# A change to a kernel

A Trainium2 kernel in Tile for eight cores. Each change is traced through the code before it is run; then its result is given, and at the end why.

## The inputs

From the reference program:

~~~python
kernel_name = 'mk_seq_preln_d1_jaxref_r4_cf9b87'
~~~

The reference program's inputs, by name, type and shape, before any split over the cores:

~~~text
L0_attn_input_tensor: bfloat16 [4, 1024, 256]
L0_attn_ln_gamma: bfloat16 [256]
L0_attn_ln_beta: bfloat16 [256]
L0_attn_W_in: bfloat16 [256, 1160]
L0_attn_b_in: bfloat16 [1160]
L0_attn_A_log: bfloat16 [8]
L0_attn_D_skip: bfloat16 [8]
L0_attn_dt_bias: bfloat16 [8]
L0_attn_W_out: bfloat16 [512, 256]
L0_attn_b_out: bfloat16 [256]
L0_ffn_Wr: bfloat16 [8, 256]
L0_ffn_br: bfloat16 [8]
L0_ffn_Wl1: bfloat16 [8, 256, 1024]
L0_ffn_bl1: bfloat16 [8, 1024]
L0_ffn_Wl2: bfloat16 [8, 512, 256]
L0_ffn_bl2: bfloat16 [8, 256]
L0_ffn_biases_N: bfloat16 [8]
~~~

## The kernel

This version passes the check below. Parts that the changes do not touch are left out, as marked.

~~~python
import concourse.bass as bass
from concourse import mybir
from concourse.libnrt import PhysicalAddress
from concourse.replica_groups import get_dma_mask_from_physical, logical_to_physical_core_id
F32 = mybir.dt.float32
BF = mybir.dt.bfloat16
ACT = mybir.ActivationFunctionType
OP = mybir.AluOpType
EPS = 1e-5
CAP = 64
NT = 4
SCHED = """
xs_of 3; bt_copy; fb_copy; tri_a 2; tri_a 1; dec_copy; pdec_copy 1; xw_of 0; xw_of 1; dtx_p 1; exchange;
dtx_p 0; pdec_copy 3; hp_dec 1; ct_mm; ct_copy; st_mm 0; d_mm 2 0; l_exp 2 0; d_mm 1 1; l_exp 1 1;
d_mm 1 0; l_exp 1 0; d_mm 2 1; l_exp 2 1; d_mm 3 0; gram_mm 0; gram_mask 0; m_v 0; h_copy; hb_p 1; dtx_p 2;
st_dec_p 1; bo_swap; dtx_p 3; pdec_copy 2; base_p 0; base_p 1; xw_of 2; d_mm 3 1; l_exp 3 1; l_exp 3 0;
z_mm 0; z_act 0; in_mm 0; ti 0 0; m_v 1; ti 0 1; z_mm 1; z_act 1; in_mm 1; ti 1 0; loads; ti 1 1; y_mm 0;
yo_mm 0; y_gate 0; y_mm 1; yo_mm 1; y_gate 1; t_mm 0; yt_copy 0; gram_mm 2; gram_mask 2; m_v 2; t_mm 1;
yt_copy 1; o_mm 0; x_add 0; bn 0; aggr 0; o_mm 1; x_add 1; rs_add 0; bn 1; aggr 1; rs_add 1; rs_pow 0;
rs_pow 1; hp_dec 2; n2_of 0; z_mm 3; st_mm 1; v_mm; v_copy; n2_of 1; st_add 1; st_dec_p 2; hp_dec 3;
hb_p 2; base_p 3; z_mm 2; tr_mm 0; nt_s 0; tr_mm 1; nt_s 1; z_act 2; top_mm 0; top_max 0; top_mk 0;
top_sc 0; st_mm 2; rank_mm 0; top_mm 1; top_max 1; rank_pos 0; top_mk 1; slots 0; g_ms 0; g_th 0; y_mm 2;
rank_mm 1; rank_pos 1; slots 1; top_sc 1; g_ew 0; st_add 2; spin1; ga_mm 0 1; xg_s 0 1; ga_mm 0 0;
xg_s 0 0; in_mm 2; ti 2 1; ti 2 0; g_gw 0; hb_v 3; pw 0; base_p 2; ga_mm 1 1; xg_s 1 1; ga_mm 1 0; yo_mm 2;
xg_s 1 0; y_gate 2; in_mm 3; ti 3 1; g_ms 1; ti 3 0; m_v 3; up 0 0 0; sa 0 0 2; z_act 3; g_th 1; sa 0 0 0;
g_ew 1; g_gw 1; pw 1; pt_zero; t_mm 2; yt_copy 2; up 0 1 0; sa 0 1 2; pt_mm 0; pt_copy 0; up 0 0 1;
hT 0 0 0; hT 0 0 2; y_mm 3; up 0 1 1; hT 0 1 2; up 0 3 0; up 0 2 0; sa 0 2 0; sa 0 1 0; sa 0 2 2; sa 0 3 0;
hT 0 1 0; pt_mm 1; down 0 0; yo_mm 3; ys 0 0; pt_copy 1; o_mm 2; x_add 2; y_gate 3; bn 2; up 0 4 0;
sa 0 4 2; sa 0 3 2; sa 0 4 0; up 0 3 1; gt_mm 0; gt_copy 0; up 0 2 1; hT 0 2 2; aggr 2; up 0 4 1; hT 0 4 2;
rs_add 2; hT 0 3 0; hT 0 2 0; rs_pow 2; n2_of 2; hT 0 4 0; hT 0 3 2; down 0 1; ys 0 1; t_mm 3; yt_copy 3;
up 0 5 1; up 0 5 0; sa 0 5 2; sa 0 5 0; scat 0 0; tr_mm 2; nt_v 2; o_mm 3; x_add 3; bn 3; down 0 2; ys 0 2;
top_mm 2; top_max 2; aggr 3; top_mk 2; rs_add 3; top_sc 2; hT 0 5 0; rs_pow 3; down 0 4; ys 0 4; up 0 6 0;
sa 0 6 0; rank_mm 2; rank_pos 2; n2_of 3; g_ms 2; slots 2; hT 0 5 2; g_th 2; up 0 7 1; down 0 3; ys 0 3;
tr_mm 3; nt_s 3; sa 0 6 2; up 0 6 1; hT 0 6 0; ga_mm 2 0; xg_s 2 0; top_mm 3; top_max 3; top_mk 3;
top_sc 3; hT 0 6 2; ga_mm 2 1; scat 0 1; xg_s 2 1; up 0 7 0; sa 0 7 0; rank_mm 3; rank_pos 3; g_ms 3;
slots 3; g_ew 2; down 0 5; ys 0 5; g_th 3; down 0 6; scat 0 2; ys 0 6; sa 0 7 2; ga_mm 3 1; xg_v 3 1;
hT 0 7 0; cnt_mm; scat 0 3; cnt_copy; g_ew 3; g_gw 2; hT 0 7 2; g_gw 3; pw 2; ga_mm 3 0; scat 0 4;
scat 0 5; scat 0 6; xg_s 3 0; up 1 0 0; sa 1 0 2; sa 1 0 0; up 1 0 1; hT 1 0 2; cnt_max; hT 1 0 0;
down 0 7; ys 0 7; up 1 1 0; gt_mm 1; gt_copy 1; pt_mm 2; scat 0 7; pt_copy 2; x2 0; up 1 1 1; down 1 0;
ys 1 0; sa 1 1 0; sa 1 1 2; hT 1 1 0; hT 1 1 2; overflow; pw 3; send 0; up 1 4 0; up 1 3 0; sa 1 3 2;
up 1 2 0; sa 1 2 2; sa 1 3 0; sa 1 2 0; sa 1 4 2; up 1 2 1; hT 1 2 2; up 1 3 1; hT 1 3 0; hT 1 2 0;
hT 1 3 2; up 1 6 0; up 1 5 0; sa 1 5 0; sa 1 5 2; sa 1 6 2; sa 1 4 0; up 1 5 1; hT 1 5 0; pt_mm 3;
down 1 2; ys 1 2; pt_copy 3; up 1 7 0; sa 1 7 0; up 1 6 1; up 1 4 1; hT 1 4 2; hT 1 5 2; hT 1 4 0;
hT 1 6 2; up 1 7 1; down 1 3; ys 1 3; down 1 1; ys 1 1; sa 1 7 2; sa 1 6 0; hT 1 7 2; hT 1 6 0; hT 1 7 0;
scat 1 0; down 1 4; scat 1 1; scat 1 2; ys 1 4; down 1 5; scat 1 3; ys 1 5; down 1 6; ys 1 6; down 1 7;
scat 1 4; scat 1 5; scat 1 6; ys 1 7; scat 1 7; x2 1; send 1"""
ORDERED = {mybir.EngineType.PE, mybir.EngineType.Activation, mybir.EngineType.DVE, mybir.EngineType.Pool}
def input_shard_spec():
    return {"L0_attn_input_tensor": (("core_a", "core_b"), "hbm", None)}
def kernel(tc, ins, outs):
    nc = tc.nc
    V, S, G, PE = nc.vector, nc.scalar, nc.gpsimd, nc.tensor
    out = outs[0]
    x = ins["L0_attn_input_tensor"]
    W_in, W_out = ins["L0_attn_W_in"], ins["L0_attn_W_out"]
    Wl1, Wl2 = ins["L0_ffn_Wl1"], ins["L0_ffn_Wl2"]
    with (
        tc.sbuf_pool(name="const", bufs=1) as cp,
        tc.sbuf_pool(name="work", bufs=2) as wp,
        tc.psum_pool(name="ps", bufs=1) as pp,
    ):
        def ps_t():
            return pp.tile([128, 1024], BF, tag="pt", name="pt", bufs=2)
        def ps_m(shape=(128, 512)):
            return pp.tile(list(shape), F32, tag="mm", name="mm", bufs=6)
        x_sb = cp.tile([128, NT, 256], BF, name="x_sb")
# ... lines 67 to 69 left out
        w_in = cp.tile([128, 2, 1160], BF, name="w_in")
        w_inv = W_in[:, :].rearrange("(k p) n -> p k n", p=128)
        nc.scalar.dma_start(out=w_in[:, :, 512:1160], in_=w_inv[:, :, 512:1160])
        vec = cp.tile([4, 128], BF, name="vec")
        nc.sync.dma_start(out=vec[0:2, :], in_=ins["L0_attn_ln_gamma"][:].rearrange("(k p) -> k p", p=128))
        nc.sync.dma_start(out=vec[2:4, :], in_=ins["L0_attn_ln_beta"][:].rearrange("(k p) -> k p", p=128))
        srow = cp.tile([1, 32], BF, name="srow")
        nc.sync.dma_start(out=srow[:, 0:8], in_=ins["L0_attn_A_log"][:].unsqueeze(0))
        nc.sync.dma_start(out=srow[:, 8:16], in_=ins["L0_attn_D_skip"][:].unsqueeze(0))
        hp = cp.tile([128, 256], BF, name="hp")
        V.memset(hp[:], 0.0)
        PT = cp.tile([128, 2, 2, 8, 128], BF, name="PT")
        PTv = PT[:].rearrange("p h i (q r) t -> p (h i q) r t", r=2)
        G.memset(PTv[64:128, :, 0, :], 0.0)
        ones = cp.tile([128, 512], BF, name="ones")
        V.memset(ones[:], 1.0)
        o128 = ones[:, 0:128]
        mhalf = cp.tile([128, 4], F32, name="mhalf")
        V.memset(mhalf[:], -0.5)
        one1 = cp.tile([128, 1], F32, name="one1")
        V.memset(one1[:], 0.0)
        brow = cp.tile([128, 1160], BF, name="brow")
        V.memset(brow[:], 0.0)
        nc.sync.dma_start(out=brow[0:1, :], in_=ins["L0_attn_b_in"][:].unsqueeze(0))
        nc.sync.dma_start(out=brow[1:2, 1152:1160], in_=ins["L0_attn_dt_bias"][:].unsqueeze(0))
        w_cc = cp.tile([128, 2, 128], BF, name="w_cc")
        b_cc = cp.tile([128, 128], BF, name="b_cc")
        V.memset(b_cc[:], 0.0)
        for g in range(2):
            nc.sync.dma_start(out=w_cc[:, :, g * 64 : (g + 1) * 64], in_=w_inv[:, :, 1088:1152])
            nc.sync.dma_start(out=b_cc[0:1, g * 64 : (g + 1) * 64], in_=ins["L0_attn_b_in"][1088:1152].unsqueeze(0))
        nc.sync.dma_start(out=w_in[:, :, 0:512], in_=w_inv[:, :, 0:512])
        w_out = cp.tile([128, 4, 256], BF, name="w_out")
        nc.sync.dma_start(out=w_out[:], in_=W_out[:, :].rearrange("(k p) n -> p k n", p=128))
        bl2 = cp.tile([8, 256], BF, name="bl2")
        nc.sync.dma_start(out=bl2[:], in_=ins["L0_ffn_bl2"][:, :])
        bl2s = cp.tile([8, 256], BF, name="bl2s")
        def swapped(t):
            return [t[e ^ 1 : (e ^ 1) + 1, :] for e in range(8)]
        for e, row in enumerate(swapped(ins["L0_ffn_bl2"])):
            nc.sync.dma_start(out=bl2s[e : e + 1, :], in_=row)
        wl1 = cp.tile([128, 8, 2, 1024], BF, name="wl1")
        wl2 = cp.tile([128, 8, 4, 256], BF, name="wl2")
        def load_experts(q, part):
            if part & 1:
                nc.sync.dma_start(
                    out=wl1[:, 2 * q : 2 * q + 2, :, :],
                    in_=Wl1[2 * q : 2 * q + 2, :, :].rearrange("e (k p) n -> p e k n", p=128),
                )
            if part & 2:
                nc.sync.dma_start(
                    out=wl2[:, 2 * q : 2 * q + 2, :, :],
                    in_=Wl2[2 * q : 2 * q + 2, :, :].rearrange("e (k p) n -> p e k n", p=128),
                )
        vec2 = cp.tile([64, 128], BF, name="vec2")
        wr = cp.tile([16, 256], BF, name="wr")
        bo = cp.tile([128, 288], BF, name="bo")
        V.memset(bo[:], 0.0)
        nc.sync.dma_start(out=bo[0:1, 0:256], in_=ins["L0_attn_b_out"][:].unsqueeze(0))
        nc.sync.dma_start(out=bo[0:1, 256:264], in_=ins["L0_ffn_br"][:].unsqueeze(0))
        nc.sync.dma_start(out=bo[0:1, 264:272], in_=ins["L0_ffn_br"][:].unsqueeze(0))
        nc.sync.dma_start(out=bo[1:2, 264:272], in_=ins["L0_ffn_biases_N"][:].unsqueeze(0))
        nc.sync.dma_start(out=wr[0:8, :], in_=ins["L0_ffn_Wr"][:, :])
        for e, row in enumerate(swapped(ins["L0_ffn_Wr"])):
# ... lines 134 to 136 left out
        ident = cp.tile([128, 128], BF, name="ident")
        triU = cp.tile([128, 128], BF, name="triU")
        triS = cp.tile([128, 128], BF, name="triS")
        m1 = cp.tile([128, 128], BF, name="m1")
        triX = cp.tile([128, 128, 8], BF, name="triX")
        iotaX = cp.tile([128, 8, 64], BF, name="iotaX")
        st = cp.tile([128, NT, 6], F32, name="st")
        mv = cp.tile([128, NT, 2], F32, name="mv")
        rv = cp.tile([128, NT], F32, name="rv")
        u = cp.tile([128, NT, 256], BF, name="u")
        nT = cp.tile([128, 2, 512], BF, name="nT")
        vcol = cp.tile([128, 4], F32, name="vcol")
        bc = cp.tile([128, 16], F32, name="bc")
        eA = cp.tile([128, 8], F32, name="eA")
        D_bc = cp.tile([128, 8], BF, name="D_bc")
        dmy = cp.tile([128, 1], F32, name="dmy")
        dt = cp.tile([128, NT, 8], F32, name="dt")
        a = cp.tile([128, NT, 8], BF, name="a")
        ecs = cp.tile([128, 152], F32, name="ecs")
        dtw = cp.tile([128, 2, NT, 8], F32, name="dtw")
        xwF = cp.tile([128, NT, 8, 64], BF, name="xwF")
        DI = cp.tile([128, 8, 128], BF, name="DI")
        xs = cp.tile([128, NT, 8, 64], BF, name="xs")
        xw = cp.tile([128, 3, 8, 64], BF, name="xw")
        dtx = cp.tile([128, NT, 8, 64], BF, name="dtx")
        Bt = cp.tile([128, NT, 64], BF, name="Bt")
        BT = cp.tile([64, 512], BF, name="BT")
        CT = cp.tile([128, 512], BF, name="CT")
        dec = cp.tile([128, NT, 4], F32, name="dec")
        pdec = cp.tile([128, NT, 4], F32, name="pdec")
        H = cp.tile([128, 3, 256], F32, name="H")
        hb = cp.tile([128, NT, 256], BF, name="hb")
        Fb = cp.tile([128, 256], BF, name="Fb")
        aU = cp.tile([128, NT, 128, 8], BF, name="aU")
        M = cp.tile([128, NT, 8, 128], BF, name="M")
        sz = cp.tile([128, NT, 512], BF, name="sz")
        r1 = cp.tile([128, NT], F32, name="r1")
        nm1 = cp.tile([128, NT], F32, name="nm1")
        base = cp.tile([128, NT, 256], F32, name="base")
        vcol2 = cp.tile([128, 64], F32, name="vcol2")
        wrT = cp.tile([128, 2, 2, 16], BF, name="wrT")
        x1 = cp.tile([128, NT, 256], F32, name="x1")
        n2 = cp.tile([128, NT, 256], BF, name="n2")
        ga = [[cp.tile([128, 4, 512], BF, name=f"ga{hf}{j}") for j in range(2)] for hf in range(2)]
        def x2_of(c):
            return ga[c // 2][0][:, 0, c % 2 * 256 : c % 2 * 256 + 256]
        s2 = cp.tile([128, NT, 6], F32, name="s2")
        m2 = cp.tile([128, NT, 2], F32, name="m2")
        def spin(n, w=512):
            pw = ps_m()
            for _ in range(n):
                PE.matmul(pw[:, 0:w], lhsT=o128, rhs=ones[:, 0:w], start=True, stop=True)
        def spin_in(t, n):
            for _ in range(n):
                PE.matmul(t[:, 0:512], lhsT=o128, rhs=ones[:], start=True, stop=True)
        def tok(k, c):
            return nT[:, k, c * 128 : (c + 1) * 128]
        def proj(dst, c, lo, hi):
            PE.matmul(dst, lhsT=tok(0, c), rhs=w_in[:, 0, lo:hi], start=True, stop=False)
            PE.matmul(dst, lhsT=tok(1, c), rhs=w_in[:, 1, lo:hi], start=False, stop=False)
            PE.matmul(dst, lhsT=o128, rhs=brow[:, lo:hi], start=False, stop=True)
        def rows(t):
            return t.rearrange("p h d -> p (h d)")
        def route(logical, target):
            src, dst = logical_to_physical_core_id(logical), logical_to_physical_core_id(target)
            return PhysicalAddress.from_phys(dst), get_dma_mask_from_physical(src, dst)
# ... lines 203 to 206 left out
        ):
# ... lines 208 to 214 left out
            for c in range(NT):
                V.bn_stats(out=st[:, c, :], in_=x_sb[:, c, :])
                if c % 2:
# ... lines 218 to 220 left out
                    V.tensor_scalar(out=rv[:, hs], in0=mv[:, hs, 1], scalar1=1.0 + EPS, scalar2=EPS * EPS,
                                    op0=OP.mult, op1=OP.add)
                    G.tensor_tensor(out=rv[:, hs], in0=rv[:, hs], in1=mhalf[:, 0:2], op=OP.pow)
            spin(6)
# ... lines 225 to 229 left out
            V.tensor_copy(out=bc[:], in_=pb[:, 0:16])
            V.tensor_copy(out=D_bc[:], in_=pb[:, 8:16])
            V.tensor_scalar(out=r1[:], in0=mv[:, :, 1], scalar1=EPS, scalar2=None, op0=OP.add)
            S.activation(out=eA[:], in_=bc[:, 0:8], func=ACT.Exp)
            S.activation(out=dmy[:], in_=eA[:, 0:1], func=ACT.Softplus)
            G.tensor_copy(out=triX[:], in_=triU[:].unsqueeze(2).to_broadcast([128, 128, 8]))
            G.tensor_tensor(out=DI[:], in0=ident[:].unsqueeze(1).to_broadcast([128, 8, 128]),
                            in1=D_bc[:].unsqueeze(2).to_broadcast([128, 8, 128]), op=OP.mult)
            G.affine_select(out=triS[:], in_=o128, compare_op=OP.is_gt, fill=0.0, base=0,
# ... lines 239 to 259 left out
            def x_proj(c):
                px[c] = ps_m()
                proj(px[c][:], c, 512, 1024)
# ... lines 263 to 287 left out
            def ec(b, c):
                return ecs[:, 32 * b + 8 * c : 32 * b + 8 * c + 8]
            def a_tri(q, c):
                q.tensor_tensor(out=aU[:, c], in0=triX[:], in1=a[:, c, :].unsqueeze(1).to_broadcast([128, 128, 8]),
                                op=OP.mult)
# ... lines 293 to 296 left out
            def d_mats(c):
                Ls[c] = wp.tile([128, 8, 128], BF, name="L", bufs=4)
                for g in range(2):
                    pD = ps_m()
                    PE.matmul(pD[:], lhsT=m1[:], rhs=aU[:, c, 64 * g : 64 * g + 64, :].rearrange("p t h -> p (t h)"),
                              start=True, stop=True)
                    S.activation(out=Ls[c][:, :, 64 * g : 64 * g + 64], in_=pD[:].rearrange("p (t h) -> p h t", h=8),
                                 func=ACT.Exp)
# ... lines 305 to 310 left out
            def xw_final(c):
                V.tensor_tensor(out=xwF[:, c], in0=px[c][:].rearrange("p (h d) -> p h d", h=8),
                                in1=dtw[:, 0, c, :].unsqueeze(2).to_broadcast([128, 8, 64]), op=OP.mult)
            def xs_copy(c):
                S.copy(out=rows(xs[:, c]), in_=px[c][:])
            def xw_chunk(c):
                G.tensor_tensor(out=xw[:, c], in0=xs[:, c],
                                in1=dtw[:, 1, c, :].unsqueeze(2).to_broadcast([128, 8, 64]), op=OP.mult)
            def dtx_of(c):
                G.tensor_tensor(out=dtx[:, c], in0=xs[:, c],
                                in1=dt[:, c, :].unsqueeze(2).to_broadcast([128, 8, 64]), op=OP.mult)
# ... lines 322 to 330 left out
            def final_state(c):
                for g in range(2):
                    PE.matmul(pF[64 * g : 64 * g + 64, 0:256], lhsT=Bt[:, c, :],
                              rhs=rows(xwF[:, c, 4 * g : 4 * g + 4, :]), start=(c == 0), stop=(c == 3))
# ... lines 335 to 342 left out
            rs = cp.tile([128, NT], F32, name="rs")
            n2T = cp.tile([128, NT, 2, 128], BF, name="n2T")
            mx = cp.tile([128, NT, 8], F32, name="mx")
            mk = cp.tile([128, NT, 8], BF, name="mk")
            sc = cp.tile([128, NT, 8], F32, name="sc")
            pos = cp.tile([128, NT, 8], BF, name="pos")
            ms = cp.tile([128, NT, 8], F32, name="ms")
            sS = cp.tile([128, NT], F32, name="sS")
            th = cp.tile([128, NT, 8], F32, name="th")
            gw = cp.tile([128, NT, 8], BF, name="gw")
            P = cp.tile([128, NT, 8, 64], BF, name="P")
            gT = cp.tile([8, 2, 2, 128], BF, name="gT")
            cnt = cp.tile([1, 32], F32, name="cnt")
            top = cp.tile([1, 8], F32, name="top")
            over = cp.tile([1, 1], mybir.dt.int32, name="over")
            ps_of, sb_of = {}, {}
            def pm(key):
                ps_of[key] = ps_m()
                return ps_of[key]
            def p_t(key):
                ps_of[key] = ps_t()
                return ps_of[key]
            def sb(key, shape, bufs, dt_=BF):
                sb_of[key] = wp.tile(shape, dt_, name=key[0], bufs=bufs)
                return sb_of[key]
            def h4(t):
                return t.rearrange("p (h d) -> p h d", h=4)
            def h8(t):
                return t.rearrange("p (h d) -> p h d", h=8)
            F = {}
            def piece(f):
                F[f.__name__] = f
                return f
            @piece
            def fb_copy():
                S.copy(out=Fb[:], in_=pF[:, 0:256])
            @piece
            def bt_copy():
                S.copy(out=BT[:], in_=pB[0:64, :])
            @piece
            def dec_copy():
                for g in range(2):
                    ps = slice(64 * g, 64 * g + 64)
                    V.tensor_copy(out=dec[ps], in_=ecs[ps, 64:96].rearrange("p (c h) -> p c h", h=8)[:, :, 4 * g : 4 * g + 4])
            @piece
            def pdec_copy(c):
                for g in range(2):
                    ps = slice(64 * g, 64 * g + 64)
                    G.tensor_copy(out=pdec[ps, c], in_=ecs[ps, 120 + 8 * c + 4 * g : 124 + 8 * c + 4 * g])
            @piece
            def tri_a(c):
                a_tri(V, c)
            @piece
            def loads():
                V.tensor_copy(out=wl1[0:1, 2:8:2, 0, 0:1], in_=Fb[0:1, 0:3].unsqueeze(2))
                V.tensor_copy(out=wl2[0:1, 0:8:2, 0, 0:1], in_=Fb[0:1, 0:4].unsqueeze(2))
                load_experts(0, 2)
                for q in (1, 2, 3):
                    load_experts(q, 3)
            @piece
            def exchange():
                for arm in tc.SwitchCoreId([mybir.EngineType.Pool], n=128):
                    if arm.logical % 2:
                        cc.wait_inc(cc.sems[4], route(arm.logical - 1, arm.logical)[1].bit_count(), acquire=[hp[:]])
                    else:
                        pa, mask = route(arm.logical, arm.logical + 1)
                        cc.remote_dma(hp[:], Fb[:], remote_sem=cc.sems[4], pid=pa.pnc, routing_id=pa.rid,
                                      dma_engine_mask=mask)
            @piece
            def ct_mm():
                p = pm("ct")
                for k in range(2):
                    PE.matmul(p[:], lhsT=w_cc[:, k, :], rhs=nT[:, k, :], start=(k == 0), stop=False)
                PE.matmul(p[:], lhsT=b_cc[:], rhs=ones[:], start=False, stop=True)
            @piece
            def ct_copy():
                S.copy(out=CT[:], in_=ps_of["ct"][:])
            @piece
            def xs_of(c):
                xs_copy(c)
            @piece
            def xw_of(c):
                xw_chunk(c)
            @piece
            def dtx_p(c):
                dtx_of(c)
            @piece
            def d_mm(c, g):
                PE.matmul(pm(("d", c, g))[:], lhsT=m1[:],
                          rhs=aU[:, c, 64 * g : 64 * g + 64, :].rearrange("p t h -> p (t h)"), start=True, stop=True)
            @piece
            def l_exp(c, g):
                if c not in Ls:
                    Ls[c] = wp.tile([128, 8, 128], BF, name="L", bufs=4)
                S.activation(out=Ls[c][:, :, 64 * g : 64 * g + 64],
                             in_=ps_of["d", c, g][:].rearrange("p (t h) -> p h t", h=8), func=ACT.Exp)
            @piece
            def base_a(c):
                S.activation(out=base[:, c, :], in_=x_sb[:, c, :], func=ACT.Identity, scale=r1[:, c : c + 1],
                             bias=nm1[:, c : c + 1])
            @piece
            def base_p(c):
                G.tensor_scalar(out=base[:, c, :], in0=x_sb[:, c, :], scalar1=r1[:, c : c + 1],
                                scalar2=nm1[:, c : c + 1], op0=OP.mult, op1=OP.add)
            @piece
            def z_mm(c):
                proj(pm(("z", c))[:], c, 0, 512)
            @piece
            def z_act(c):
                S.activation(out=sz[:, c, :], in_=ps_of["z", c][:], func=ACT.Silu)
            @piece
            def gram_mm(c):
                p = pm(("g", c))
                for j in range(2):
                    cs = slice((c + j) * 128, (c + j + 1) * 128)
                    PE.matmul(p[:, j * 128 : j * 128 + 128], lhsT=BT[:, cs], rhs=CT[0:64, cs], start=(j == 0),
                              stop=(j == 1))
            @piece
            def gram_mask(c):
                g2 = sb(("Gm", c), [128, 2, 128], 2)
                V.tensor_tensor(out=g2[:], in0=ps_of["g", c][:, 0:256].rearrange("p (j t) -> p j t", j=2),
                                in1=triU[:].unsqueeze(1).to_broadcast([128, 2, 128]), op=OP.mult)
            def m_mul(q, c):
                q.tensor_tensor(out=M[:, c, :, :], in0=Ls[c][:],
                                in1=sb_of["Gm", c // 2 * 2][:, c % 2, :].unsqueeze(1).to_broadcast([128, 8, 128]), op=OP.mult)
            @piece
            def m_v(c):
                m_mul(V, c)
            @piece
            def m_p(c):
                m_mul(G, c)
            @piece
            def st_mm(c):
                p = pm(("s", c))
                for g in range(2):
                    PE.matmul(p[64 * g : 64 * g + 64, 0:256], lhsT=Bt[:, c, :],
                              rhs=rows(xw[:, c, 4 * g : 4 * g + 4, :]), start=True, stop=True)
            @piece
            def h_copy():
                V.tensor_copy(out=H[:, 0, :], in_=ps_of["s", 0][:, 0:256])
            def st_dec(q, c):
                q.tensor_tensor(out=sb(("hd", c), [128, 4, 64], 3, F32)[:], in0=h4(H[:, c - 1, :]),
                                in1=dec[:, c, :].unsqueeze(2).to_broadcast([128, 4, 64]), op=OP.mult)
            @piece
            def st_dec_v(c):
                st_dec(V, c)
            @piece
            def st_dec_p(c):
                st_dec(G, c)
            @piece
            def st_add(c):
                V.tensor_tensor(out=H[:, c, :], in0=rows(sb_of["hd", c][:]), in1=ps_of["s", c][:, 0:256], op=OP.add)
            @piece
            def hp_dec(c):
                G.tensor_tensor(out=sb(("ht", c), [128, 4, 64], 3, F32)[:], in0=h4(hp[:]),
                                in1=pdec[:, c, :].unsqueeze(2).to_broadcast([128, 4, 64]), op=OP.mult)
            def make_hb(q, c):
                q.tensor_tensor(out=hb[:, c, :], in0=rows(sb_of["ht", c][:]), in1=H[:, c - 1, :], op=OP.add)
            @piece
            def hb_v(c):
                make_hb(V, c)
            @piece
            def hb_p(c):
                make_hb(G, c)
            @piece
            def in_mm(c):
                cs = slice(c * 128, (c + 1) * 128)
                for g in range(2):
                    ps = slice(64 * g, 64 * g + 64)
                    st_in = hb[ps, c, :] if c else hp[ps, :]
                    PE.matmul(pm(("i", c, g))[:, 0:256], lhsT=CT[ps, cs], rhs=st_in, start=True, stop=True)
            @piece
            def ti(c, g):
                if ("ti", c) not in sb_of:
                    sb(("ti", c), [128, 8, 64], 4)
                V.tensor_tensor(out=sb_of["ti", c][:, 4 * g : 4 * g + 4, :], in0=h4(ps_of["i", c, g][:, 0:256]),
                                in1=ec(0, c)[:, 4 * g : 4 * g + 4].unsqueeze(2).to_broadcast([128, 4, 64]), op=OP.mult)
            @piece
            def y_mm(c):
                p = pm(("y", c))
                for h in range(8):
                    PE.matmul(p[:, h * 64 : (h + 1) * 64], lhsT=DI[:, h, :], rhs=xs[:, c, h, :], start=(h == 0), stop=False)
                for h in range(8):
                    PE.matmul(p[:, h * 64 : (h + 1) * 64], lhsT=M[:, c, h, :], rhs=dtx[:, c, h, :], start=False, stop=False)
            @piece
            def yo_mm(c):
                PE.matmul(ps_of["y", c][:], lhsT=ident[:], rhs=rows(sb_of["ti", c][:]), start=False, stop=True)
            @piece
            def y_gate(c):
                V.tensor_tensor(out=sb(("yg", c), [128, 512], 4)[:], in0=ps_of["y", c][:], in1=sz[:, c, :], op=OP.mult)
            @piece
            def t_mm(c):
                p = p_t(("t", c))
                for k in range(4):
                    PE.transpose(p[:, k * 128 : (k + 1) * 128], sb_of["yg", c][:, k * 128 : (k + 1) * 128], ident[:])
            @piece
            def yt_copy(c):
                S.copy(out=rows(sb(("yT", c), [128, 4, 128], 4)[:]), in_=ps_of["t", c][:, 0:512])
            @piece
            def o_mm(c):
                p = pm(("o", c))
                for k in range(4):
                    PE.matmul(p[:, 0:256], lhsT=sb_of["yT", c][:, k, :], rhs=w_out[:, k, :], start=(k == 0), stop=False)
                PE.matmul(p[:, 0:256], lhsT=o128, rhs=bo[:, 0:256], start=False, stop=True)
            @piece
            def x_add(c):
                V.tensor_tensor(out=x1[:, c, :], in0=ps_of["o", c][:, 0:256], in1=base[:, c, :], op=OP.add)
            @piece
            def bn(c):
                V.bn_stats(out=s2[:, c, :], in_=x1[:, c, :])
            @piece
            def aggr(c):
                V.bn_aggr(out=m2[:, c, :], in_=s2[:, c, :])
            @piece
            def rs_add(c):
                V.tensor_scalar(out=rs[:, c : c + 1], in0=m2[:, c, 1:2], scalar1=EPS, scalar2=None, op0=OP.add)
            @piece
            def rs_pow(c):
                G.tensor_tensor(out=rs[:, c : c + 1], in0=rs[:, c : c + 1], in1=mhalf[:, 0:1], op=OP.pow)
            @piece
            def n2_of(c):
                V.tensor_scalar(out=n2[:, c, :], in0=x1[:, c, :], scalar1=m2[:, c, 0:1], scalar2=rs[:, c : c + 1],
                                op0=OP.subtract, op1=OP.mult)
            @piece
            def v_mm():
                p = p_t("v")
                PE.transpose(p[:, 0:64], vec2[:, :], ident[0:64, 0:64])
                for k in range(2):
                    PE.transpose(p[:, 64 + k * 16 : 80 + k * 16], wr[:, k * 128 : (k + 1) * 128], ident[0:16, 0:16])
            @piece
            def v_copy():
                p = ps_of["v"]
                V.tensor_copy(out=vcol2[:], in_=p[:, 0:64])
                V.tensor_copy(out=wrT[:].rearrange("p k o (b e) -> p (k o) b e", b=2),
                              in_=p[:, 64:96].rearrange("p (k e) -> p k e", k=4).unsqueeze(2).to_broadcast([128, 4, 2, 8]))
            @piece
            def bo_swap():
                v = bo[0:2, 256:288].rearrange("p (o q h) -> p o q h", o=2, h=2)
                for h in range(2):
                    G.tensor_copy(out=v[:, 1, :, h], in_=v[:, 0, :, 1 - h])
            @piece
            def tr_mm(c):
                p = p_t(("n", c))
                for k in range(2):
                    PE.transpose(p[:, k * 128 : (k + 1) * 128], n2[:, c, k * 128 : (k + 1) * 128], ident[:])
            def nt_copy(q, c):
                q(out=n2T[:, c], in_=ps_of["n", c][:, 0:256].rearrange("p (k t) -> p k t", k=2))
            @piece
            def nt_s(c):
                nt_copy(S.copy, c)
            @piece
            def nt_v(c):
                nt_copy(V.tensor_copy, c)
            @piece
            def top_mm(c):
                o = pm(("r", c))[:, 0:16]
                PE.matmul(o, lhsT=o128, rhs=bo[:, 256 + c % 2 * 16 : 272 + c % 2 * 16], start=True, stop=False)
                for k in range(2):
                    PE.matmul(o, lhsT=n2T[:, c, k, :], rhs=wrT[:, k, c % 2, :], start=False, stop=(k == 1))
            @piece
            def top_max(c):
                V.max(out=mx[:, c, :], in_=ps_of["r", c][:, 8:16])
            @piece
            def top_mk(c):
                V.tensor_tensor(out=mk[:, c, :], in0=ps_of["r", c][:, 8:16], in1=mx[:, c, 1:2].to_broadcast([128, 8]),
                                op=OP.is_ge)
            @piece
            def top_sc(c):
                V.tensor_copy(out=sc[:, c, :], in_=ps_of["r", c][:, 0:8])
            @piece
            def rank_mm(c):
                PE.matmul(pm(("k", c))[:, 0:8], lhsT=triS[:], rhs=mk[:, c, :], start=True, stop=True)
            @piece
            def rank_pos(c):
                V.scalar_tensor_tensor(out=pos[:, c, :], in0=mk[:, c, :], scalar=-256.0, in1=ps_of["k", c][:, 0:8],
                                       op0=OP.mult, op1=OP.add)
            @piece
            def cnt_mm():
                PE.matmul(pm("cnt")[:, 0:32], lhsT=o128, rhs=rows(mk[:]), start=True, stop=True)
            @piece
            def cnt_copy():
                V.tensor_copy(out=cnt[:], in_=ps_of["cnt"][0:1, 0:32])
            @piece
            def cnt_max():
                V.max(out=top[:], in_=cnt[:])
                V.tensor_scalar(out=over[:], in0=top[:, 0:1], scalar1=CAP + 0.5, scalar2=None, op0=OP.is_gt)
            @piece
            def slots(c):
                V.tensor_tensor(out=P[:, c], in0=iotaX[:], in1=pos[:, c, :].unsqueeze(2).to_broadcast([128, 8, 64]),
                                op=OP.is_equal)
            @piece
            def g_ms(c):
                V.scalar_tensor_tensor(out=ms[:, c, :], in0=sc[:, c, :], scalar=-0.5, in1=mk[:, c, :],
                                       op0=OP.mult, op1=OP.mult, accum_out=sS[:, c : c + 1])
            @piece
            def g_th(c):
                S.activation(out=th[:, c, :], in_=sc[:, c, :], func=ACT.Tanh, bias=sS[:, c : c + 1])
            @piece
            def g_ew(c):
                V.tensor_scalar(out=th[:, c, :], in0=th[:, c, :], scalar1=0.5, scalar2=0.5, op0=OP.mult, op1=OP.add)
            @piece
            def g_gw(c):
                V.tensor_tensor(out=gw[:, c, :], in0=th[:, c, :], in1=mk[:, c, :], op=OP.mult)
            @piece
            def ga_mm(c, k):
                hf, i = c // 2, c % 2
                if (hf, "xg") not in sb_of:
                    sb_of[hf, "xg"] = wp.tile([128, 2, 4, 4, 64], BF, name="xg")
                p = ps_of["xg", c, k] = pp.tile([128, 512], F32, tag="pt", name="pg", bufs=2)
                PE.matmul(p[:], lhsT=n2[:, c, k * 128 : (k + 1) * 128], rhs=rows(P[:, c]), start=True, stop=True)
            def xg_copy(q, c, k):
                xv = sb_of[c // 2, "xg"][:, k].rearrange("p q (h i) s -> p (q h) i s", i=2)
                q(out=xv[:, :, c % 2, :], in_=ps_of["xg", c, k][:].rearrange("p (e c) -> p e c", e=8))
            @piece
            def xg_s(c, k):
                xg_copy(S.copy, c, k)
            @piece
            def xg_v(c, k):
                xg_copy(V.tensor_copy, c, k)
            @piece
            def pw(c):
                G.tensor_tensor(out=P[:, c], in0=P[:, c], in1=gw[:, c, :].unsqueeze(2).to_broadcast([128, 8, 64]),
                                op=OP.mult)
            @piece
            def pt_zero():
                G.memset(PTv[0:64, :, 1, :], 0.0)
            @piece
            def pt_mm(c):
                p = p_t(("p", c))
                for q in range(4):
                    PE.transpose(p[:, q * 128 : (q + 1) * 128], P[:, c, 2 * q : 2 * q + 2, :].rearrange("p h s -> p (h s)"), ident[:])
            @piece
            def pt_copy(c):
                i = c % 2
                for h in range(2):
                    ps = slice(64 * h, 64 * h + 64)
                    S.copy(out=PTv[ps, 8 * (c // 2) + 4 * i : 8 * (c // 2) + 4 * i + 4, h, :],
                           in_=ps_of["p", c][ps, 0:512].rearrange("p (q t) -> p q t", q=4))
            @piece
            def gt_mm(hf):
                p = ps_of["gt", hf] = pp.tile([128, 1024], BF, tag="mm", name="gtp", bufs=6)
                for i in range(2):
                    PE.transpose(p[0:8, i * 128 : (i + 1) * 128], gw[:, 2 * hf + i, :], ident[:])
            @piece
            def gt_copy(hf):
                S.copy(out=gT[:, hf].rearrange("p i t -> p (i t)"), in_=ps_of["gt", hf][0:8, 0:256])
            @piece
            def up(hf, e, b):
                bs = slice(1, 3) if e % 2 else slice(0, 4, 3)
                xe = sb_of[hf, "xg"][:, :, e // 2, bs, :]
                p = pm(("u", hf, e, b))
                for m in range(4):
                    for k in range(2):
                        PE.matmul(p[:, m * 128 : (m + 1) * 128],
                                  lhsT=wl1[:, e, k, 512 * b + m * 128 : 512 * b + (m + 1) * 128],
                                  rhs=xe[:, k], start=(k == 0), stop=(k == 1))
            @piece
            def sa(hf, e, m0):
                for m in (m0, m0 + 1):
                    j = e * 8 + m
                    S.activation(out=sb(("sa", hf, e, m), [128, 128], 8)[:], in_=ps_of["u", hf, e, 0][:, m * 128 : (m + 1) * 128],
                                 func=ACT.Silu, bias=vcol2[:, j : j + 1])
            @piece
            def hT(hf, e, m0):
                if ("hT", hf, e) not in sb_of:
                    sb(("hT", hf, e), [128, 4, 128], 6)
                for m in (m0, m0 + 1):
                    j = e * 8 + m
                    V.scalar_tensor_tensor(out=sb_of["hT", hf, e][:, m, :], in0=ps_of["u", hf, e, 1][:, m * 128 : (m + 1) * 128],
                                           scalar=vcol2[:, j + 4 : j + 5], in1=sb_of["sa", hf, e, m][:], op0=OP.add,
                                           op1=OP.mult)
            @piece
            def down(hf, e):
                p = ps_of["dn", hf, e] = pp.tile([128, 512], F32, tag="pt", name="pd", bufs=2)
                for m in range(4):
                    PE.matmul(p[:, 0:256], lhsT=sb_of["hT", hf, e][:, m, :], rhs=wl2[:, e, m, :], start=(m == 0), stop=(m == 3))
            @piece
            def ys(hf, e):
                S.copy(out=sb(("ys", hf, e), [128, 256], 8)[:], in_=ps_of["dn", hf, e][:, 0:256])
            @piece
            def scat(hf, e):
                if e == 0:
                    p = pm(("acc", hf))
                    for i in range(2):
                        PE.matmul(p[:, i * 256 : i * 256 + 256], lhsT=gT[:, hf, i, :], rhs=(bl2, bl2s)[i][:], start=(i == 0), stop=False)
                p = ps_of["acc", hf]
                for i in range(2):
                    PE.matmul(p[:, i * 256 : i * 256 + 256], lhsT=PT[:, hf, i, e ^ i, :], rhs=sb_of["ys", hf, e][:],
                              start=False, stop=(e == 7 and i == 1))
            @piece
            def x2(hf):
                V.tensor_tensor(out=ga[hf][0][:, 0, :], in0=ps_of["acc", hf][:],
                                in1=x1[:, 2 * hf : 2 * hf + 2, :].rearrange("p c d -> p (c d)"), op=OP.add)
            @piece
            def spin1():
                spin(1)
            def overflow():
                def ps_o():
                    return pp.tile([128, 512], F32, tag="pt", name="po", bufs=2)
                over_r = nc.values_load(over[:, :], min_val=0, max_val=1)
                with tc.If(over_r > 0):
                    iotaY = aU[:, 0, 0:64, :].rearrange("p t h -> p (t h)").rearrange("p (e s) -> p e s", e=8)
                    V.tensor_scalar(out=iotaY, in0=iotaX[:], scalar1=float(CAP), scalar2=None, op0=OP.add)
                    P2 = aU[:, 1].rearrange("p t h -> p (t h)").rearrange("p (i e s) -> p i e s", i=2, e=8)
                    xg2 = M[:, 0:2].rearrange("p a (z k) (i s) -> p (a z) k i s", k=2, i=2)
# ... lines 748 to 752 left out
                    for hf in range(2):
                        dst = (lambda c: x1[:, c, :]) if hf else x2_of
                        for i in range(2):
                            c = 2 * hf + i
                            V.tensor_tensor(out=P2[:, i], in0=iotaY,
                                            in1=pos[:, c, :].unsqueeze(2).to_broadcast([128, 8, 64]),
                                            op=OP.is_equal)
                            for k in range(2):
# ... lines 761 to 802 left out
            ov = out[:, :, :].rearrange("b s d -> (b s) d").rearrange("(r c p) d -> p r c d", r=8, p=128)
            def send(hf):
                for arm in tc.SwitchCoreId([mybir.EngineType.Pool, mybir.EngineType.SP], n=128):
                    r = arm.logical % 8
# ... lines 807 to 823 left out
~~~

## The check

Each version is built for the chip and then run in the instruction-level simulator with its race detector on. The run must end, and the outputs must be finite and agree with the reference within bounds. A version can fail by a data race, a semaphore race, a deadlock, NaN or inf, wrong values, a read of memory that it has not written, or a refusal by the build. The simulator fills memory that was never written with NaN and refuses most reads of bytes that still belong to an earlier tile. Tile gives a tile its slot at its first write; tiles of one tag take their slots in the order in which the code first writes them, while other ready work may be reordered; a deadlock over slots is found when the kernel is built.

## Change 1, to the kernel above

~~~diff
--- before.py
+++ after.py
@@ -10,40 +10,40 @@
 CAP = 64
 NT = 4
 SCHED = """
-xs_of 3; bt_copy; fb_copy; tri_a 2; tri_a 1; dec_copy; pdec_copy 1; xw_of 0; xw_of 1; dtx_p 1; exchange;
-dtx_p 0; pdec_copy 3; hp_dec 1; ct_mm; ct_copy; st_mm 0; d_mm 2 0; l_exp 2 0; d_mm 1 1; l_exp 1 1;
-d_mm 1 0; l_exp 1 0; d_mm 2 1; l_exp 2 1; d_mm 3 0; gram_mm 0; gram_mask 0; m_v 0; h_copy; hb_p 1; dtx_p 2;
-st_dec_p 1; bo_swap; dtx_p 3; pdec_copy 2; base_p 0; base_p 1; xw_of 2; d_mm 3 1; l_exp 3 1; l_exp 3 0;
-z_mm 0; z_act 0; in_mm 0; ti 0 0; m_v 1; ti 0 1; z_mm 1; z_act 1; in_mm 1; ti 1 0; loads; ti 1 1; y_mm 0;
-yo_mm 0; y_gate 0; y_mm 1; yo_mm 1; y_gate 1; t_mm 0; yt_copy 0; gram_mm 2; gram_mask 2; m_v 2; t_mm 1;
-yt_copy 1; o_mm 0; x_add 0; bn 0; aggr 0; o_mm 1; x_add 1; rs_add 0; bn 1; aggr 1; rs_add 1; rs_pow 0;
-rs_pow 1; hp_dec 2; n2_of 0; z_mm 3; st_mm 1; v_mm; v_copy; n2_of 1; st_add 1; st_dec_p 2; hp_dec 3;
-hb_p 2; base_p 3; z_mm 2; tr_mm 0; nt_s 0; tr_mm 1; nt_s 1; z_act 2; top_mm 0; top_max 0; top_mk 0;
-top_sc 0; st_mm 2; rank_mm 0; top_mm 1; top_max 1; rank_pos 0; top_mk 1; slots 0; g_ms 0; g_th 0; y_mm 2;
-rank_mm 1; rank_pos 1; slots 1; top_sc 1; g_ew 0; st_add 2; spin1; ga_mm 0 1; xg_s 0 1; ga_mm 0 0;
-xg_s 0 0; in_mm 2; ti 2 1; ti 2 0; g_gw 0; hb_v 3; pw 0; base_p 2; ga_mm 1 1; xg_s 1 1; ga_mm 1 0; yo_mm 2;
-xg_s 1 0; y_gate 2; in_mm 3; ti 3 1; g_ms 1; ti 3 0; m_v 3; up 0 0 0; sa 0 0 2; z_act 3; g_th 1; sa 0 0 0;
-g_ew 1; g_gw 1; pw 1; pt_zero; t_mm 2; yt_copy 2; up 0 1 0; sa 0 1 2; pt_mm 0; pt_copy 0; up 0 0 1;
-hT 0 0 0; hT 0 0 2; y_mm 3; up 0 1 1; hT 0 1 2; up 0 3 0; up 0 2 0; sa 0 2 0; sa 0 1 0; sa 0 2 2; sa 0 3 0;
-hT 0 1 0; pt_mm 1; down 0 0; yo_mm 3; ys 0 0; pt_copy 1; o_mm 2; x_add 2; y_gate 3; bn 2; up 0 4 0;
-sa 0 4 2; sa 0 3 2; sa 0 4 0; up 0 3 1; gt_mm 0; gt_copy 0; up 0 2 1; hT 0 2 2; aggr 2; up 0 4 1; hT 0 4 2;
-rs_add 2; hT 0 3 0; hT 0 2 0; rs_pow 2; n2_of 2; hT 0 4 0; hT 0 3 2; down 0 1; ys 0 1; t_mm 3; yt_copy 3;
-up 0 5 1; up 0 5 0; sa 0 5 2; sa 0 5 0; scat 0 0; tr_mm 2; nt_v 2; o_mm 3; x_add 3; bn 3; down 0 2; ys 0 2;
-top_mm 2; top_max 2; aggr 3; top_mk 2; rs_add 3; top_sc 2; hT 0 5 0; rs_pow 3; down 0 4; ys 0 4; up 0 6 0;
-sa 0 6 0; rank_mm 2; rank_pos 2; n2_of 3; g_ms 2; slots 2; hT 0 5 2; g_th 2; up 0 7 1; down 0 3; ys 0 3;
-tr_mm 3; nt_s 3; sa 0 6 2; up 0 6 1; hT 0 6 0; ga_mm 2 0; xg_s 2 0; top_mm 3; top_max 3; top_mk 3;
-top_sc 3; hT 0 6 2; ga_mm 2 1; scat 0 1; xg_s 2 1; up 0 7 0; sa 0 7 0; rank_mm 3; rank_pos 3; g_ms 3;
-slots 3; g_ew 2; down 0 5; ys 0 5; g_th 3; down 0 6; scat 0 2; ys 0 6; sa 0 7 2; ga_mm 3 1; xg_v 3 1;
-hT 0 7 0; cnt_mm; scat 0 3; cnt_copy; g_ew 3; g_gw 2; hT 0 7 2; g_gw 3; pw 2; ga_mm 3 0; scat 0 4;
-scat 0 5; scat 0 6; xg_s 3 0; up 1 0 0; sa 1 0 2; sa 1 0 0; up 1 0 1; hT 1 0 2; cnt_max; hT 1 0 0;
-down 0 7; ys 0 7; up 1 1 0; gt_mm 1; gt_copy 1; pt_mm 2; scat 0 7; pt_copy 2; x2 0; up 1 1 1; down 1 0;
-ys 1 0; sa 1 1 0; sa 1 1 2; hT 1 1 0; hT 1 1 2; overflow; pw 3; send 0; up 1 4 0; up 1 3 0; sa 1 3 2;
-up 1 2 0; sa 1 2 2; sa 1 3 0; sa 1 2 0; sa 1 4 2; up 1 2 1; hT 1 2 2; up 1 3 1; hT 1 3 0; hT 1 2 0;
-hT 1 3 2; up 1 6 0; up 1 5 0; sa 1 5 0; sa 1 5 2; sa 1 6 2; sa 1 4 0; up 1 5 1; hT 1 5 0; pt_mm 3;
-down 1 2; ys 1 2; pt_copy 3; up 1 7 0; sa 1 7 0; up 1 6 1; up 1 4 1; hT 1 4 2; hT 1 5 2; hT 1 4 0;
-hT 1 6 2; up 1 7 1; down 1 3; ys 1 3; down 1 1; ys 1 1; sa 1 7 2; sa 1 6 0; hT 1 7 2; hT 1 6 0; hT 1 7 0;
-scat 1 0; down 1 4; scat 1 1; scat 1 2; ys 1 4; down 1 5; scat 1 3; ys 1 5; down 1 6; ys 1 6; down 1 7;
-scat 1 4; scat 1 5; scat 1 6; ys 1 7; scat 1 7; x2 1; send 1"""
+xs_of 3; fb_copy; bt_copy; tri_a 1; tri_a 2; base_p 3; pdec_copy 1; dtx_p 0; xw_of 0; exchange; bo_swap;
+hp_dec 1; pdec_copy 3; base_p 0; pdec_copy 2; dtx_p 1; dtx_p 2; hp_dec 2; xw_of 1; xw_of 2; xd_p 3; loads;
+ct_mm; ct_copy; d_mm 3 1; l_exp 3 1; d_mm 2 1; d_mm 2 0; l_exp 2 0; l_exp 2 1; gram_mm 0; gram_mask 0;
+d_mm 1 0; st_mm 0; h_copy; m_v 0; hb_v 1; dec_copy; st_dec_p 1; d_mm 1 1; l_exp 1 1; l_exp 1 0; d_mm 3 0;
+l_exp 3 0; in_mm 0; ti 0 1; ti 0 0; m_v 1; z_mm 0; z_act 0; y_mm 0; yo_mm 0; in_mm 1; ti 1 1; ti 1 0;
+y_gate 0; v_mm; v_copy; z_mm 1; z_act 1; y_mm 1; yo_mm 1; y_gate 1; t_mm 0; yt_copy 0; gram_mm 2;
+gram_mask 2; m_v 2; t_mm 1; yt_copy 1; base_a 1; o_mm 0; x_add 0; bn 0; aggr 0; o_mm 1; x_add 1; rs_add 0;
+bn 1; aggr 1; rs_add 1; rs_pow 0; rs_pow 1; xd_p 2; base_p 2; spin1; st_mm 1; st_add 1; n2_of 0; n2_of 1;
+st_dec_p 2; hb_p 2; hp_dec 3; z_mm 3; z_mm 2; tr_mm 0; nt_s 0; st_mm 2; tr_mm 1; nt_s 1; z_act 2; top_mm 0;
+top_max 0; top_mk 0; top_sc 0; g_ms 0; g_th 0; top_mm 1; top_max 1; rank_mm 0; rank_pos 0; top_mk 1;
+slots 0; spin1; y_mm 2; rank_mm 1; rank_pos 1; st_add 2; slots 1; top_sc 1; hb_p 3; pt_zero; dtx_p 3;
+ga_mm 0 1; xg_s 0 1; ga_mm 0 0; xg_s 0 0; in_mm 2; ti 2 1; g_ms 1; ti 2 0; ti_add 2; spin1; ga_mm 1 1;
+xg_s 1 1; ga_mm 1 0; xg_s 1 0; z_act 3; in_mm 3; yo_mm 2; ti 3 0; g_ew 0; ti 3 1; g_gw 0; m_v 3; y_gate 2;
+ti_add 3; pw 0; up 0 1 0; sa 0 1 2; sa 0 1 0; g_th 1; up 0 4 0; sa 0 4 0; up 0 3 0; up 0 0 0; sa 0 0 2;
+sa 0 0 0; t_mm 2; yt_copy 2; sa 0 3 2; up 0 0 1; hT 0 0 2; hT 0 0 0; g_ew 1; up 0 2 0; sa 0 2 0; sa 0 4 2;
+sa 0 3 0; y_mm 3; yo_mm 3; y_gate 3; up 0 1 1; o_mm 2; x_add 2; hT 0 1 0; bn 2; aggr 2; rs_add 2; hT 0 1 2;
+rs_pow 2; down 0 0; t_mm 3; yt_copy 3; sa 0 2 2; up 0 4 1; hT 0 4 0; hT 0 4 2; n2_of 2; up 0 6 0; sa 0 6 0;
+pt_mm 0; pt_copy 0; ys 0 0; sa 0 6 2; up 0 5 0; sa 0 5 0; o_mm 3; x_add 3; bn 3; up 0 2 1; hT 0 2 2;
+g_gw 1; aggr 3; hT 0 2 0; rs_add 3; pw 1; rs_pow 3; down 0 1; tr_mm 2; nt_s 2; sa 0 5 2; ys 0 1; up 0 3 1;
+up 0 7 1; top_mm 2; top_max 2; top_mk 2; hT 0 3 0; hT 0 3 2; down 0 4; ys 0 4; up 0 5 1; pt_mm 1;
+pt_copy 1; rank_mm 2; rank_pos 2; top_sc 2; n2_of 3; slots 2; up 0 6 1; up 0 7 0; gt_mm 0; gt_copy 0;
+sa 0 7 2; tr_mm 3; nt_v 3; hT 0 5 0; hT 0 5 2; g_ms 2; down 0 2; ys 0 2; scat 0 0; ga_mm 2 1; xg_s 2 1;
+g_th 2; top_mm 3; top_sc 3; top_max 3; top_mk 3; hT 0 6 2; hT 0 6 0; g_ew 2; g_ms 3; g_gw 2; down 0 3;
+scat 0 1; ys 0 3; ga_mm 2 0; scat 0 2; xg_s 2 0; sa 0 7 0; pw 2; rank_mm 3; rank_pos 3; slots 3; down 0 5;
+ys 0 5; cnt_mm; cnt_copy; hT 0 7 2; down 0 6; scat 0 3; ys 0 6; ga_mm 3 0; scat 0 4; xg_s 3 0; ga_mm 3 1;
+scat 0 5; scat 0 6; xg_s 3 1; g_th 3; g_ew 3; hT 0 7 0; pt_mm 2; up 1 0 0; sa 1 0 2; up 1 1 0; sa 1 1 2;
+sa 1 0 0; up 1 4 0; sa 1 4 0; sa 1 4 2; up 1 0 1; hT 1 0 2; g_gw 3; hT 1 0 0; cnt_max; pw 3; down 0 7;
+ys 0 7; pt_copy 2; up 1 2 0; sa 1 2 2; sa 1 2 0; sa 1 1 0; up 1 2 1; scat 0 7; x2 0; up 1 7 0; up 1 3 0;
+down 1 0; ys 1 0; gt_mm 1; gt_copy 1; sa 1 3 2; up 1 5 0; sa 1 5 2; up 1 3 1; up 1 1 1; overflow; sa 1 5 0;
+sa 1 3 0; sa 1 7 2; hT 1 2 2; hT 1 2 0; hT 1 1 0; hT 1 1 2; hT 1 3 0; hT 1 3 2; send 0; up 1 4 1; pt_mm 3;
+pt_copy 3; up 1 5 1; hT 1 5 2; hT 1 5 0; up 1 6 0; up 1 7 1; hT 1 7 2; hT 1 4 0; hT 1 4 2; down 1 1;
+ys 1 1; down 1 2; ys 1 2; sa 1 7 0; sa 1 6 0; up 1 6 1; hT 1 6 0; down 1 3; ys 1 3; sa 1 6 2; hT 1 6 2;
+hT 1 7 0; down 1 5; ys 1 5; scat 1 0; down 1 4; scat 1 1; scat 1 2; ys 1 4; down 1 6; ys 1 6; down 1 7;
+scat 1 3; scat 1 4; scat 1 5; scat 1 6; ys 1 7; scat 1 7; x2 1; send 1"""
 ORDERED = {mybir.EngineType.PE, mybir.EngineType.Activation, mybir.EngineType.DVE, mybir.EngineType.Pool}
 def input_shard_spec():
     return {"L0_attn_input_tensor": (("core_a", "core_b"), "hbm", None)}
@@ -176,7 +176,7 @@
         vcol2 = cp.tile([128, 64], F32, name="vcol2")
         wrT = cp.tile([128, 2, 2, 16], BF, name="wrT")
         x1 = cp.tile([128, NT, 256], F32, name="x1")
-        n2 = cp.tile([128, NT, 256], BF, name="n2")
+        n2 = u
         ga = [[cp.tile([128, 4, 512], BF, name=f"ga{hf}{j}") for j in range(2)] for hf in range(2)]
         def x2_of(c):
             return ga[c // 2][0][:, 0, c % 2 * 256 : c % 2 * 256 + 256]
@@ -481,7 +481,7 @@
             def h_copy():
                 V.tensor_copy(out=H[:, 0, :], in_=ps_of["s", 0][:, 0:256])
             def st_dec(q, c):
-                q.tensor_tensor(out=sb(("hd", c), [128, 4, 64], 3, F32)[:], in0=h4(H[:, c - 1, :]),
+                q.tensor_tensor(out=sb(("hd", c), [128, 4, 64], 2, F32)[:], in0=h4(H[:, c - 1, :]),
                                 in1=dec[:, c, :].unsqueeze(2).to_broadcast([128, 4, 64]), op=OP.mult)
             @piece
             def st_dec_v(c):
@@ -520,10 +520,19 @@
             @piece
             def y_mm(c):
                 p = pm(("y", c))
+                if c < 2:
+                    for h in range(8):
+                        PE.matmul(p[:, h * 64 : (h + 1) * 64], lhsT=DI[:, h, :], rhs=xs[:, c, h, :], start=(h == 0), stop=False)
                 for h in range(8):
-                    PE.matmul(p[:, h * 64 : (h + 1) * 64], lhsT=DI[:, h, :], rhs=xs[:, c, h, :], start=(h == 0), stop=False)
-                for h in range(8):
-                    PE.matmul(p[:, h * 64 : (h + 1) * 64], lhsT=M[:, c, h, :], rhs=dtx[:, c, h, :], start=False, stop=False)
+                    PE.matmul(p[:, h * 64 : (h + 1) * 64], lhsT=M[:, c, h, :], rhs=dtx[:, c, h, :],
+                              start=(c > 1 and h == 0), stop=False)
+            @piece
+            def xd_p(c):
+                G.tensor_tensor(out=sb(("xd", c), [128, 8, 64], 2)[:], in0=xs[:, c],
+                                in1=D_bc[:].unsqueeze(2).to_broadcast([128, 8, 64]), op=OP.mult)
+            @piece
+            def ti_add(c):
+                V.tensor_tensor(out=sb_of["ti", c][:], in0=sb_of["ti", c][:], in1=sb_of["xd", c][:], op=OP.add)
             @piece
             def yo_mm(c):
                 PE.matmul(ps_of["y", c][:], lhsT=ident[:], rhs=rows(sb_of["ti", c][:]), start=False, stop=True)
@@ -537,7 +546,7 @@
                     PE.transpose(p[:, k * 128 : (k + 1) * 128], sb_of["yg", c][:, k * 128 : (k + 1) * 128], ident[:])
             @piece
             def yt_copy(c):
-                S.copy(out=rows(sb(("yT", c), [128, 4, 128], 4)[:]), in_=ps_of["t", c][:, 0:512])
+                S.copy(out=rows(sb(("yT", c), [128, 4, 128], 3)[:]), in_=ps_of["t", c][:, 0:512])
             @piece
             def o_mm(c):
                 p = pm(("o", c))
@@ -700,7 +709,7 @@
             def sa(hf, e, m0):
                 for m in (m0, m0 + 1):
                     j = e * 8 + m
-                    S.activation(out=sb(("sa", hf, e, m), [128, 128], 8)[:], in_=ps_of["u", hf, e, 0][:, m * 128 : (m + 1) * 128],
+                    S.activation(out=sb(("sa", hf, e, m), [128, 128], 16)[:], in_=ps_of["u", hf, e, 0][:, m * 128 : (m + 1) * 128],
                                  func=ACT.Silu, bias=vcol2[:, j : j + 1])
             @piece
             def hT(hf, e, m0):
~~~

### Trace

1. Hunks in order.
   - SCHED is replaced. It moves most pieces and adds `xd_p`, `ti_add`, `base_a 1`, `hb_v 1`, `hb_p 3`, `nt_s 2`, `nt_v 3`, `xg_s 3 1` and extra `spin1`. It touches tags mm (6), pt (2), sa, hT, ys, L and ht.
   - `n2 = u` aliases two const tiles.
   - `hd` goes from 3 to 2 buffers.
   - `y_mm` skips the DI products for c > 1 and gives `start` to the first M product. `xd_p` and `ti_add` are new, and tag xd has 2 buffers.
   - `yT` goes from 4 to 3 buffers.
   - `sa` goes from 8 to 16 buffers.

2. Space per partition. Dropping n2 gives -4*256*2 = -2048. xd adds 2*8*64*2 = +2048. sa adds 8*128*2 = +2048. hd gives -4*64*4 = -1024 and yT gives -4*128*2 = -1024. The sum is 0 bytes, and PSUM tags are unchanged.

3. `n2 = u`. Both are `[128, NT, 256]` BF, and `u` is created earlier in the function. Does a reader of `u` come after `n2_of`? `u` appears in no printed piece. Its uses must lie in the left-out setup ahead of SCHED, where nT is formed, while nT itself is a separate tile. The first write, `n2_of 0`, follows `rs_pow 0`, and Tile tracks write-after-read on one tile. Left-out overflow lines could name `u`; nothing printed shows it.

4. `y_mm` for c = 2, 3. Eight M products write columns 0..511 of one bank. Only h == 0 has `start=True`, which clears the bits of the whole bank. The Trainium skill's PSUM page says later matmuls without that flag overwrite where the bit is clear, so h = 1..7 land correctly. `yo_mm` then adds ident times ti with `stop=True`. The DI term was `ident*D` applied to xs. Now `xd` = xs*D_bc is added into ti before `yo_mm`: the same value, with one extra bf16 rounding.

5. Are xd and ti ready in order? `xd_p 3` follows `xs_of 3`; D_bc is written in the setup. `xd_p` is on Pool with SBUF operands only, and `ti_add` is on DVE with SBUF operands. The order is `ti 2 1; g_ms 1; ti 2 0; ti_add 2 ... yo_mm 2`, and `ti 3 0 ... ti 3 1 ... ti_add 3 ... yo_mm 3`. Two xd tiles sit in two slots.

6. hd and yT. Only `st_dec_p 1` and `st_dec_p 2` exist, so two hd slots cover them. yT 0 is released by `o_mm 0`, long before `yt_copy 3`, the fourth tile.

7. Producers in the moved early part. `hp_dec 1` and `hp_dec 2` follow `exchange` and their `pdec_copy`. `dec_copy` precedes `st_dec_p 1`. `hb_v 1` follows `h_copy` and `hp_dec 1`. `st_dec_p 2` and `hb_p 2` follow `st_add 1`. `hb_p 3` follows `st_add 2` and `hp_dec 3`. `base_p 3` runs before `exchange`; its r1 is set in the setup, and since no printed piece writes nm1, that too must be setup. `exchange` follows `fb_copy`, its source. `loads` reads Fb after `fb_copy`.

8. Routing chain.
   - c = 2 runs `n2_of 2`, `tr_mm 2`, `nt_s 2`, `top_mm 2`, `top_mk 2`, `rank_mm 2`, `slots 2`, `ga_mm`, `pw 2`; `g_gw 2` precedes `pw 2`.
   - c = 3 has `ga_mm 3 0` and `ga_mm 3 1` before `pw 3`, and `g_gw 3` before it too. `cnt_mm` follows all four `top_mk`.
   - `pw 3` now precedes `overflow`. The printed part of overflow builds P2 from `pos`, which pw leaves alone; pw 0 to pw 2 already preceded overflow before.
   - All xg copies of a half precede its first `up`.

9. mm tag, 6 slots, live tiles counted in code order. First stretch: d 2 1 and d 2 0 make 2; y 0 with two i tiles makes 3. Middle: z 3, s 2, r 1, y 2, k 1 make 5, then `rank_pos 1`, `st_add 2`, `top_sc 1` bring it to 2. Half 0: u071, u061, u070 plus gt 0 are 4; after `gt_copy` and `scat 0 0`, acc 0 and r 3 make 5. Later: u121, u170, u130, u150, u131 are 5, and `up 1 1 1` takes the sixth slot. Each is released by sa or hT later. No mm tile is first written until `up 1 4 1`, after hT 1 2, hT 1 1, hT 1 3, `sa 1 5 0` and `sa 1 3 0` leave only u170.

10. Does overflow then need an mm slot while six are held? Its `ps_o` draws from tag pt; the lines where tiles are used are left out, so that is not settled further. At that point pt has none live: `ys 1 0` has released the last.

11. sa tag, 16 slots, in pairs of tiles. Half 0 peaks at 7 pairs (01, 01, 040, 032, 020, 042, 030). In half 1, before overflow: 112, 140, 142, 122, 120, 110, 132, 152 are 8 pairs, exactly 16. Nothing ahead of the `If` lacks a slot.

12. After overflow `sa 1 5 0` wants a ninth pair while its freeing piece `hT 1 2 2` stands later in code. Is that a cycle? `hT 1 2 2` runs on DVE and reads u121 and sa 1 2, both already issued; the DVE work before it (`cnt_max`, `x2 0`, overflow) does not wait on `sa 1 5 0`. So DVE proceeds, frees a pair, and ACT continues. `sa 1 3 0` gets the pair of `hT 1 2 0`, and `sa 1 7 2` that of `hT 1 1 0`. `hT 1 3 0` needs `sa 1 3 0`, which needs only the hT 1 2 pieces. No cycle forms.

13. hT tag, 6 slots: 12, 11, 13, 15, 17, 14 make 6; `down 1 1` and `down 1 2` follow before `hT 1 6 0`. pt tag, 2 slots: `down 0 0` with t 3, then with `pt_mm 0` after `yt_copy 3`; `pt_mm 2` with `down 0 7`. Two at most. ys stays under 8.

14. Completeness. Every up, sa and hT of both halves appears once, and each hT follows its `up ... 1` and its sa (for example `sa 1 7 2` before `hT 1 7 2`, `sa 1 7 0` before `hT 1 7 0`). scat runs 0 to 7 in both halves. `scat 0 0` follows `pt_copy 0`, `pt_copy 1`, `gt_copy 0` and `ys 0 0`; `scat 1 0` follows `pt_copy 3`. `pt_zero` precedes `pt_copy 0`.

15. Weighing. No certain fault turns up. The riskiest places are the full mm and sa tags around `overflow`, closed by the counts of 6 and 16 at that point and by `hT 1 2 2` depending on nothing behind it. The alias `n2 = u` is closed by the absence of later printed readers and by dependency tracking on one tile. The left-out overflow lines are the remaining doubt. A pass is forecast.

Verdict before the run: it passes the check (chance of passing: 88 in 100).

### Result

The version passed the check.

## Why change 1 passed

A near version deadlocked:

~~~text
concourse.bass_interp.DeadlockException: Deadlock detected!
Tile sa_1032 (needed by I-1033, InstActivation from kernel.py::712) is waiting for a slot of tag 'sa' (without tag= or offset=, a tile's tag is its name) of pool 'work' (bufs=8); all of that tag's slots are held by sa_1006, sa_1008, sa_1019, sa_1021, sa_889, sa_891, sa_925, sa_927.
If the tiles on a line above must be live at the same time, raise bufs= for their tag or give some of them another tag.
Core 0, ins I-1035, InstActivation from kernel.py::712 deadlocked waiting for instruction I-1033, InstActivation from kernel.py::712 to start in instruction I-1035
[cut]
~~~

From that version to this one:

~~~diff
--- before.py
+++ after.py
@@ -177,5 +177,5 @@
         wrT = cp.tile([128, 2, 2, 16], BF, name="wrT")
         x1 = cp.tile([128, NT, 256], F32, name="x1")
-        n2 = cp.tile([128, NT, 256], BF, name="n2")
+        n2 = u
         ga = [[cp.tile([128, 4, 512], BF, name=f"ga{hf}{j}") for j in range(2)] for hf in range(2)]
         def x2_of(c):
@@ -710,5 +710,5 @@
                 for m in (m0, m0 + 1):
                     j = e * 8 + m
-                    S.activation(out=sb(("sa", hf, e, m), [128, 128], 8)[:], in_=ps_of["u", hf, e, 0][:, m * 128 : (m + 1) * 128],
+                    S.activation(out=sb(("sa", hf, e, m), [128, 128], 16)[:], in_=ps_of["u", hf, e, 0][:, m * 128 : (m + 1) * 128],
                                  func=ACT.Silu, bias=vcol2[:, j : j + 1])
             @piece
~~~

The tightest place is the `sa` tag. With `8` buffers it holds four pairs. At `sa 0 5 0` the pairs of `sa 0 3 2`, `sa 0 3 0`, `sa 0 6 0` and `sa 0 6 2` still wait for their `hT` readers, so a slot must come from `hT 0 3 0`. In DVE order that piece stands behind `top_max 2`, which needs `top_mm 2`, hence `nt_s 2`. `nt_s 2` is an ACT copy that the code puts after `sa 0 5 0`, so ACT waits for DVE and DVE for ACT. The near version's message fits: eight slots are held, two older pairs (sa_889, sa_891, sa_925, sa_927) and two recent ones (sa_1006, sa_1008, sa_1019, sa_1021), and I-1035 waits behind I-1033. The message names no pieces; this pairing is likely.

With `16` the first half needs at most seven pairs (14 tiles) in code order. In the second half `sa 1 5 2` takes the eighth pair. `sa 1 5 0` needs a ninth, which `hT 1 2 2` frees: its operands are already issued and nothing before it on DVE waits for `sa 1 5 0`.

The deciding rule, a slot given at first write in code order on ordered engines, comes from the checker's stated rules and from the message. The deadlock is found at build, so no program reaches a chip.

The trace in hindsight. The forecast was right. Steps 11 and 12 decided it: seven pairs in the first half, exactly 16 tiles before `overflow`, and `hT 1 2 2` free to run all recount correctly. The trace did not spell out the cycle at `sa 0 5 0`, but its count rules it out.

Step 9 is false in "u071, u061, u070 plus gt 0 are 4". `up 0 5 1` is also live there, since `hT 0 5 0` and `hT 0 5 2` come after `gt_mm 0`, so five of six slots are held. It still fits.

Step 4 is false in "one extra bf16 rounding". `xd` and `ti` are both BF tiles, so `xd_p` rounds the product `xs*D_bc` and `ti_add` rounds the sum; the DI matmuls rounded neither, because they added the product in fp32 in PSUM. There are two extra roundings, and the passing run shows that the bounds allow them.

Steps 3, 7 and 10 rested partly on left-out lines: the uses of `u`, the writer of `nm1`, and the body of `overflow`. The pass settles these for the checker.

To carry over. When a reordered schedule lets more tiles of one tag be written before their readers, follow the in-order engine queues from the first write that lacks a slot to the reader that frees one, and check that no instruction queued behind that write stands on the path.
